# A change to a kernel

A Trainium2 kernel in Tile for eight cores. Each change is traced through the code before it is run; then its result is given, and at the end why.

## The inputs

From the reference program:

~~~python
kernel_name = 'mk_seq_postln_d1_jaxref_r8_7f47a7'
~~~

The reference program's inputs, by name, type and shape, before any split over the cores:

~~~text
L0_attn_x_BSE: bfloat16 [4, 1024, 128]
L0_attn_w_q: bfloat16 [128, 16, 64]
L0_attn_w_k: bfloat16 [128, 16, 64]
L0_attn_w_v: bfloat16 [128, 16, 64]
L0_attn_w_o: bfloat16 [128, 16, 64]
L0_ffn_W_exp: bfloat16 [128, 512]
L0_ffn_b_exp: bfloat16 [512]
L0_ffn_up_weights: bfloat16 [9, 256, 2, 2]
L0_ffn_up_bias: bfloat16 [512]
L0_ffn_down_weights: bfloat16 [9, 256, 2, 2]
L0_ffn_W_con: bfloat16 [512, 128]
L0_ffn_b_con: bfloat16 [128]
L0_ffn_down_bias: bfloat16 [128]
~~~

## The kernel

This version passes the check below.

~~~python
from contextlib import ExitStack
import concourse.bass as bass
from concourse import mybir
from concourse.libnrt import PhysicalAddress, get_dma_mask_from_physical, logical_to_physical_core_id
from concourse.masks import make_identity
BF = mybir.dt.bfloat16
F32 = mybir.dt.float32
I32 = mybir.dt.int32
ALU = mybir.AluOpType
ACT = mybir.ActivationFunctionType
AX = mybir.AxisListType
PSUM = bass.MemoryType.PSUM
EPS = 1e-5
EROOT = (0.03564453125, (128 * EPS) ** 0.5 - 0.03564453125)
RG = [list(range(8))]
def input_shard_spec():
    return {
        "L0_attn_x_BSE": (("core_a", "core_b"), None, None),
        "L0_attn_w_q": (None, "hbm", None),
        "L0_attn_w_k": (None, "hbm", None),
        "L0_attn_w_v": (None, "hbm", None),
        "L0_attn_w_o": (None, "hbm", None),
    }
def kernel(tc, ins, outs):
    nc = tc.nc
    out = outs[0]
    x = ins["L0_attn_x_BSE"]
    with ExitStack() as es:
        cst = es.enter_context(tc.tile_pool(name="cst", bufs=1))
        wrk = es.enter_context(tc.tile_pool(name="wrk", bufs=4))
        ptp = es.enter_context(tc.tile_pool(name="ptp", bufs=6))
        sps = es.enter_context(tc.tile_pool(name="sps", bufs=2, space=PSUM))
        ops = es.enter_context(tc.tile_pool(name="ops", bufs=2, space=PSUM))
        mps = es.enter_context(tc.tile_pool(name="mps", bufs=2, space=PSUM))
        def misc(name="misc", dt=F32):
            nmisc[0] += 1
            early = nmisc[0] <= 12 and nmisc[0] % 2 == 0
            return (ops if early else mps).tile([128, 512] if dt == F32 else [128, 1024], dt, name=name, tag="o" if early else "misc")
        nmisc = [0]
        ident = cst.tile([128, 128], BF, name="ident")
        make_identity(nc, ident[:])
        xk = cst.tile([128, 8, 128], BF, name="xk")
        wq = cst.tile([128, 512], BF, name="wq")
        wk = cst.tile([128, 512], BF, name="wk")
        wv = cst.tile([128, 512], BF, name="wv")
        wo = cst.tile([128, 512], BF, name="wo")
        def load_heads(eng, dst, key):
            eng.dma_start(out=dst[:], in_=ins[key][:, :, :].rearrange("e h k -> e (h k)"))
        nc.sync.dma_start(out=xk[:, 0:2, :], in_=x[0, 0:256, :].rearrange("(p j) d -> p j d", p=128))
        load_heads(nc.scalar, wk, "L0_attn_w_k")
        load_heads(nc.sync, wq, "L0_attn_w_q")
        load_heads(nc.scalar, wv, "L0_attn_w_v")
        nc.sync.dma_start(out=xk[:, 2:8, :], in_=x[0, 256:1024, :].rearrange("(j p) d -> p j d", p=128))
        load_heads(nc.sync, wo, "L0_attn_w_o")
        rank = nc.sync.partition_id()
        pid = nc.partition_id()
        par = pid % 2
        chunk = pid // 2
        other = chunk * 2 + (1 - par)
        nc.scalar.preload_act_table(ACT.Exp)
        wz = cst.tile([128, 128], BF, name="wz")
        nc.vector.memset(wz[:], 0.0)
        va = cst.tile([128, 8, 8, 65], BF, name="va")
        nc.gpsimd.memset(va[:, :, :, 64:65], 1.0)
        bw = [ins["L0_ffn_up_weights"], ins["L0_ffn_down_weights"]]
        wst = [cst.tile([128, 2, 2 ** s * 4], BF, name=f"wst{s}") for s in range(7)]
        for s in range(7):
            r = 2 ** s
            n = 64 // r
            for side in range(2):
                src = bw[side][s, bass.ds(chunk * 64, 64), :, :].rearrange("(n w) a b -> n (w a b)", w=r)
                nc.sync.dma_start(out=wst[s][:, side, :], in_=src.unsqueeze(1).to_broadcast([n, 2 * r, 4 * r]))
        w78 = cst.tile([128, 2, 2, 2, 4], BF, name="w78")
        for side in range(2):
            nc.sync.dma_start(out=w78[:, side, :, :, :].rearrange("p s n w -> p (s n) w"), in_=bw[side][7:9, :, :, :].rearrange("s (n p) a b -> p (s n) (a b)", p=128))
        w7, w8 = w78[:, :, 0, :, :], w78[:, :, 1, :, :]
        wexp = cst.tile([128, 128], BF, name="wexp")
        nc.sync.dma_start(out=wexp[:], in_=ins["L0_ffn_W_exp"][:, bass.ds(chunk * 128, 128)])
        wcon = cst.tile([128, 4, 128], BF, name="wcon")
        nc.sync.dma_start(out=wcon[:], in_=ins["L0_ffn_W_con"][:, :].rearrange("(c p) d -> p c d", p=128))
        bexp = cst.tile([128, 1], BF, name="bexp")
        upb = cst.tile([128, 4], BF, name="upb")
        brow = cst.tile([128, 129], BF, name="brow")
        nc.gpsimd.memset(brow[:], 0.0)
        nc.gpsimd.memset(brow[0:1, 128:129], EROOT[0])
        nc.gpsimd.memset(brow[32:33, 128:129], EROOT[1])
        with nc.allow_non_contiguous_dma(reason="small bias columns"):
            nc.sync.dma_start(out=bexp[:], in_=ins["L0_ffn_b_exp"][bass.ds(chunk * 128, 128)].rearrange("(p o) -> p o", o=1))
            nc.sync.dma_start(out=upb[:], in_=ins["L0_ffn_up_bias"][:].rearrange("(c p) -> p c", p=128))
        nc.sync.dma_start(out=brow[0:1, 0:128], in_=ins["L0_ffn_b_con"][:].rearrange("(o d) -> o d", o=1))
        nc.sync.dma_start(out=brow[1:2, 0:128], in_=ins["L0_ffn_down_bias"][:].rearrange("(o d) -> o d", o=1))
        idx = cst.tile([128, 7], I32, name="idx")
        bit = cst.tile([128, 7], I32, name="bit")
        nc.gpsimd.iota(idx[:], pattern=[[0, 7]], base=0, channel_multiplier=1)
        for s in range(7):
            nc.gpsimd.memset(bit[:, s:s + 1], 2 ** s)
        cent = cst.tile([128, 128], BF, name="cent")
        nc.gpsimd.tensor_scalar(out=cent[:], in0=ident[:], scalar1=1.0, scalar2=-1.0 / 128, op0=ALU.mult, op1=ALU.add)
        hcent = cst.tile([128, 128], BF, name="hcent")
        nc.gpsimd.tensor_scalar(out=hcent[:], in0=ident[:], scalar1=0.5, scalar2=-1.0 / 256, op0=ALU.mult, op1=ALU.add)
        nhalf = cst.tile([128, 4], F32, name="nhalf")
        nc.gpsimd.memset(nhalf[:], -0.5)
        ones2 = cst.tile([128, 128], BF, name="ones2")
        nc.gpsimd.memset(ones2[:], 1.0)
        xT = cst.tile([128, 1024], BF, name="xT")
        qT = cst.tile([128, 4, 1024], BF, name="qT")
        kT = cst.tile([128, 4, 1024], BF, name="kT")
        def evac(eng, dst, src):
            if eng == "a":
                nc.scalar.copy(dst, src)
            else:
                nc.vector.tensor_copy(dst, src)
        def proj_x(t, eng):
            ps = misc("xtp", BF)
            for b in range(2):
                nc.tensor.transpose(ps[:, b * 128:(b + 1) * 128], xk[:, 2 * t + b, :], ident[:])
            xd, xs = xT[:, 256 * t:256 * t + 256], ps[:, 0:256]
            if t == 0:
                xd, xs = xd.rearrange("p (q two) -> p two q", two=2), xs.rearrange("p (two q) -> p two q", two=2)
            evac(eng, xd, xs)
        def proj_qk(t, w, dst, hp0, n, eng):
            ps = misc("qkp")
            for i in range(n):
                hp = hp0 + i
                nc.tensor.matmul(ps[:, i * 256:(i + 1) * 256], lhsT=w[:, hp * 128:(hp + 1) * 128], rhs=xT[:, 256 * t:256 * t + 256], start=True, stop=True)
            evac(eng, dst[:, hp0:hp0 + n, 256 * t:256 * t + 256], ps[:, 0:n * 256].rearrange("p (n q) -> p n q", n=n))
        def proj_v(j, eng):
            ps = misc("vp")
            nc.tensor.matmul(ps[:], lhsT=xT[:, j * 128:(j + 1) * 128], rhs=wv[:], start=True, stop=True)
            evac(eng, va[:, j, :, 0:64], ps[:].rearrange("p (h k) -> p h k", h=8))
        woT = cst.tile([128, 4, 128], BF, name="woT")
        def proj_wo():
            ps = misc("wop")
            for c in range(4):
                nc.tensor.matmul(ps[:, c * 128:(c + 1) * 128], lhsT=wo[:, c * 128:(c + 1) * 128], rhs=cent[:], start=True, stop=True)
            nc.vector.tensor_copy(woT[:].rearrange("p a b -> p (a b)"), ps[:])
        def projections(t):
            e = "v"
            return [
                lambda: proj_x(t, e),
                lambda: proj_qk(t, wq, qT, 0, 2, e),
                lambda: proj_qk(t, wk, kT, 0, 2, e),
                lambda: proj_v(2 * t, e),
                lambda: proj_v(2 * t + 1, e),
                lambda: proj_qk(t, wq, qT, 2, 2, e),
                lambda: proj_qk(t, wk, kT, 2, 2, e),
            ]
        class Unit:
            pass
        units = []
        for t in range(4):
            for hp in range(4):
                order = list(range(t))
                order.insert(0 if t == 1 and hp == 3 else min(t, 1), None)
                for k, jp in enumerate(order):
                    u = Unit()
                    u.t, u.hp, u.jp = t, hp, jp
                    u.diag = jp is None
                    u.first = k == 0
                    u.last = k == t
                    units.append(u)
        def s_mm(u):
            t, hp = u.t, u.hp
            ps = sps.tile([128, 2, 512], F32, name="s", tag="s")
            p = ptp.tile([128, 2, 512], BF, name="pt", tag="pt")
            def mm(dst, hh, j, q0, n):
                r0 = hh * 64
                nc.tensor.matmul(dst, lhsT=kT[r0:r0 + 64, hp, j * 128:(j + 1) * 128], rhs=qT[r0:r0 + 64, hp, q0:q0 + n], start=True, stop=True, skip_group_check=True)
            if u.diag:
                for hh in range(2):
                    mm(ps[:, hh, 0:256], hh, 2 * t, 256 * t, 256)
                for hh in range(2):
                    mm(ps[:, hh, 256:384], hh, 2 * t + 1, 256 * t + 128, 128)
                nc.scalar.activation(p[:, :, 0:384], ps[:, :, 0:384], ACT.Exp, scale=0.125)
                pm = p[:].rearrange("p h (b q) -> p h b q", q=128)[:, :, 0::2, :]
                nc.gpsimd.affine_select(out=pm, in_=pm, pattern=[[0, 2], [0, 2], [1, 128]], compare_op=ALU.is_ge, fill=0.0, base=0, channel_multiplier=-1)
            else:
                for b in range(2):
                    for hh in range(2):
                        mm(ps[:, hh, b * 256:(b + 1) * 256], hh, 2 * u.jp + b, 256 * t, 256)
                nc.scalar.activation(p[:], ps[:], ACT.Exp, scale=0.125)
            u.p = p
        rall = cst.tile([128, 4, 4, 2, 2], F32, name="rall")
        ot = [cst.tile([128, 4, 256], BF, name=f"ot{t}") for t in range(4)]
        obox = {}
        def av_mm(u):
            t, hp = u.t, u.hp
            if u.first:
                obox[(t, hp)] = ops.tile([128, 512], F32, name="o", tag="o")
            o = obox[(t, hp)][:, 0:260].rearrange("p (a b c) -> p a b c", a=2, b=2)
            blocks = []
            for hh in range(2):
                if u.diag:
                    blocks += [(0, hh, 2 * t, 0), (1, hh, 2 * t, 128), (1, hh, 2 * t + 1, 256)]
                else:
                    blocks += [(qt, hh, 2 * u.jp + b, b * 256 + qt * 128) for b in range(2) for qt in range(2)]
            for i, (qt, hh, j, c0) in enumerate(blocks):
                nc.tensor.matmul(o[:, qt, hh, :], lhsT=u.p[:, hh, c0:c0 + 128], rhs=va[:, j, 2 * hp + hh, :], start=(u.first and i == 0), stop=u.last, skip_group_check=True)
            if u.last:
                r = rall[:, t, hp, :, :]
                nc.vector.reciprocal(r, o[:, :, :, 64])
                on = wrk.tile([128, 2, 2, 64], BF, name="on", tag="on")
                nc.vector.tensor_tensor(out=on[:], in0=o[:, :, :, 0:64], in1=r.unsqueeze(3).to_broadcast([128, 2, 2, 64]), op=ALU.mult)
                u.on = on
        def o_transpose(*us):
            ps = misc("otp", BF) if us[0].t < 2 else obox[(us[0].t, us[0].hp)][:, 260:388].bitcast(BF)
            for i, u in enumerate(us):
                for qt in range(2):
                    nc.tensor.transpose(ps[:, i * 256 + qt * 128:i * 256 + (qt + 1) * 128], u.on[:, qt, :, :].rearrange("p h k -> p (h k)"), ident[:])
            t, hp, n = us[0].t, us[0].hp, len(us)
            nc.vector.tensor_copy(ot[t][:, hp:hp + n, :].rearrange("p a b -> p (a b)"), ps[:, 0:n * 256])
        ysend = [cst.tile([128, 128], BF, name=f"ysend{t}") for t in range(4)]
        yrecv = [cst.tile([128, 8, 128], BF, name=f"yrecv{t}") for t in range(3)]
        ylast = cst.tile([128, 128], BF, name="ylast")
        fown = cst.tile([128, 2], BF, name="fown")
        nc.gpsimd.memset(fown[:], 0.0)
        flast = cst.tile([128, 8, 2], BF, name="flast")
        yown = [cst.tile([128, 128], F32, name=f"yown{t}") for t in range(4)]
        pre = [cst.tile([128, 129], F32, name=f"pre{t}") for t in range(4)]
        for t in range(4):
            nc.gpsimd.memset(pre[t][:, 128:129], (128 * EPS) ** 0.5)
        x1T = cst.tile([128, 512], BF, name="x1T")
        fsend = cst.tile([128, 512], BF, name="fsend")
        frecv = cst.tile([128, 8, 512], BF, name="frecv")
        fevery = cst.tile([128, 8, 512], BF, name="fevery")
        fcount = cst.tile([1, 1], I32, name="fcount")
        fm = cst.tile([128, 1], BF, name="fm")
        onec = cst.tile([128, 1], BF, name="onec")
        nc.gpsimd.memset(onec[:], 1.0)
        wsend = cst.tile([128, 260], BF, name="wsend")
        nc.gpsimd.memset(wsend[:], 0.0)
        wall = cst.tile([128, 8, 260], BF, name="wall")
        uall = cst.tile([128, 8, 130], BF, name="uall")
        every = [cst.tile([128, 8, 128], BF, name=f"every{t}") for t in range(4)]
        for t in range(4):
            nc.vector.memset(every[t][:], 0.0)
        class Norm:
            def __init__(self, srcs):
                n = self.n = len(srcs)
                self.srcs = srcs
                self.st = wrk.tile([128, n, 6], F32, name="st", tag=f"st{n}")
                self.mv = wrk.tile([128, n, 2], F32, name="mv", tag=f"mv{n}")
                self.ve = wrk.tile([128, n], F32, name="ve", tag=f"ve{n}")
                self.rs = wrk.tile([128, n], F32, name="rs", tag=f"rs{n}")
            def stats(self, i):
                nc.vector.bn_stats(out=self.st[:, i, :], in_=self.srcs[i])
            def aggr(self, i):
                nc.vector.bn_aggr(out=self.mv[:, i, :], in_=self.st[:, i, :])
            def rstd(self):
                nc.vector.tensor_scalar_add(self.ve[:], self.mv[:, :, 1], EPS)
                nc.gpsimd.tensor_tensor(self.rs[:], self.ve[:], nhalf[:, 0:self.n], op=ALU.pow)
            def apply(self, i, dst):
                nc.vector.tensor_scalar(out=dst, in0=self.srcs[i], scalar1=self.mv[:, i, 0:1], scalar2=self.rs[:, i:i + 1], op0=ALU.subtract, op1=ALU.mult)
        class CNorm:
            def __init__(self, srcs):
                n = self.n = len(srcs)
                self.srcs = srcs
                self.sq = wrk.tile([128, n], F32, name="sq", tag=f"sq{n}")
                self.rs = wrk.tile([128, n], F32, name="rs", tag=f"rs{n}")
            def square(self, i, on_act):
                if on_act:
                    junk = wrk.tile([128, 129], BF, name="junk", tag="junka")
                    nc.scalar.activation(junk[:], self.srcs[i], ACT.Square, accum_out=self.sq[:, i:i + 1])
                else:
                    junk = wrk.tile([128, 129], BF, name="junk", tag="junkv")
                    nc.vector.scalar_tensor_tensor(out=junk[:], in0=self.srcs[i], scalar=1.0, in1=self.srcs[i], op0=ALU.mult, op1=ALU.mult, accum_out=self.sq[:, i:i + 1])
            def rstd(self):
                nc.gpsimd.tensor_tensor(self.rs[:], self.sq[:], nhalf[:, 0:self.n], op=ALU.pow)
            def apply(self, i, dst):
                nc.vector.tensor_scalar(out=dst, in0=self.srcs[i][:, 0:128], scalar1=self.rs[:, i:i + 1], scalar2=128 ** 0.5, op0=ALU.mult, op1=ALU.mult)
        def ln_stats(srcs):
            a = Norm(srcs)
            for i in range(a.n):
                a.stats(i)
            for i in range(a.n):
                a.aggr(i)
            a.rstd()
            return a
        def ln_apply(a, dsts):
            for i, d in enumerate(dsts):
                a.apply(i, d)
        with tc.collective(replica_groups=RG, shared_outs=[wall[:], uall[:]] + [b[:] for b in yrecv[:3]] + [e[:] for e in every] + [frecv[:], fevery[:], ylast[:], flast[:]], sems=11) as cc:
            def bcast(dst, src, k):
                inc = cc.remote_dma_broadcast_einops(dst[:], src[:], remote_sem=cc.sems[k], repeat="R p f -> S p R f")
                cc.wait_inc(cc.sems[k], inc, acquire=[dst[:]])
            def route(arm, rank):
                phys = logical_to_physical_core_id(arm.logical - arm.logical % 8 + rank, arm.node_id_4)
                pa = PhysicalAddress.from_phys(phys, node_id=arm.node_id_4)
                return dict(pid=pa.pnc, routing_id=pa.rid, dma_engine_mask=get_dma_mask_from_physical(int(arm) % 128, phys))
            def arrivals(arm, ranks):
                me = int(arm) % 128
                base = arm.logical - arm.logical % 8
                return sum(get_dma_mask_from_physical(logical_to_physical_core_id(base + r, arm.node_id_4), me).bit_count() for r in ranks)
            def y_mm(y, t, hp):
                for qt in range(2):
                    yq = y[:, qt * 128:(qt + 1) * 128]
                    if hp is None:
                        lh = xT[:, 256 * t:256 * t + 256].rearrange("p (q two) -> p two q", two=2)[:, qt, :]
                        nc.tensor.matmul(yq, lhsT=lh, rhs=hcent[:], start=(qt == 0), stop=False, skip_group_check=True)
                    else:
                        lh = ot[t][:, hp, :].rearrange("p (q two) -> p two q", two=2)[:, qt, :]
                        nc.tensor.matmul(yq, lhsT=lh, rhs=woT[:, hp, :], start=False, stop=(hp == 3), skip_group_check=True)
            def finish_t(t):
                y = misc("y")
                y_mm(y, t, None)
                for hp in range(4):
                    y_mm(y, t, hp)
                send_t(t, y)
                nc.vector.tensor_copy(yown[t][:], y[:, bass.ds(par * 128, 128)])
            def flags():
                rf = rall[:].rearrange("p t a b c -> p (t a b c)")
                g1 = wrk.tile([128, 64], F32, name="g1", tag="g1")
                g2 = wrk.tile([128, 64], F32, name="g2", tag="g2")
                nc.vector.tensor_scalar(out=g1[:], in0=rf, scalar1=1e-30, scalar2=None, op0=ALU.is_ge)
                nc.vector.scalar_tensor_tensor(out=g2[:], in0=rf, scalar=1e30, in1=g1[:], op0=ALU.is_le, op1=ALU.mult)
                nc.vector.tensor_reduce(out=fown[:, 0:1], in_=g2[:], axis=AX.X, op=ALU.min)
            def send_t(t, y):
                nc.vector.tensor_copy(ysend[t][:], y[:, bass.ds((1 - par) * 128, 128)])
                yinc.append(cc.remote_dma_broadcast_einops(yrecv[t][:], ysend[t][:], remote_sem=cc.sems[0], repeat="R p f -> S p R f"))
            def swap_last(y):
                nc.vector.tensor_copy(ysend[3][:], y[:, bass.ds((1 - par) * 128, 128)])
                nc.vector.tensor_copy(yown[3][:], y[:, bass.ds(par * 128, 128)])
                for arm in tc.SwitchCoreId([mybir.EngineType.Pool]):
                    peer = arm.logical % 8 ^ 1
                    cc.remote_dma(ylast[:], ysend[3][:], remote_sem=cc.sems[1], **route(arm, peer))
                    cc.wait_inc(cc.sems[1], arrivals(arm, [peer]), acquire=[ylast[:]])
                flags()
                bcast(flast, fown, 7)
            def recv_last():
                nc.vector.tensor_tensor(out=pre[3][:, 0:128], in0=yown[3][:], in1=ylast[:], op=ALU.add)
            yinc = []
            def arrive():
                cc.wait_inc(cc.sems[0], sum(yinc), acquire=[b[:] for b in yrecv])
            def recv_t(t):
                nc.vector.tensor_tensor(out=pre[t][:, 0:128], in0=yown[t][:], in1=yrecv[t][:, bass.ds(other, 1), :].rearrange("p o d -> p (o d)"), op=ALU.add)
            def store(t, eng):
                ov = out[:, :, :].rearrange("b (t p two) d -> t p b (two d)", t=4, two=2)
                eng.dma_start(out=ov[t], in_=every[t][:].rearrange("p (b two) d -> p b (two d)", two=2))
            n1 = {}
            def norm1_stats():
                a = n1[0] = CNorm([pre[t][:] for t in range(3)])
                for t in range(3):
                    a.square(t, False)
                a.rstd()
            def count_flags():
                ps = misc("cnt")
                nc.tensor.matmul(ps[0:1, 0:1], lhsT=fm[:], rhs=onec[:], start=True, stop=True)
                nc.vector.tensor_copy(fcount[:], ps[0:1, 0:1])
            def exact_attention():
                qrow = cst.tile([128, 1], F32, name="qrow")
                krow = cst.tile([128, 1024], F32, name="krow")
                pen = cst.tile([128, 2, 1024], F32, name="pen")
                sf = cst.tile([128, 1024], F32, name="sf")
                pf = cst.tile([128, 1024], BF, name="pf")
                ptf = cst.tile([128, 8, 128], BF, name="ptf")
                qs = cst.tile([128, 256], BF, name="qs")
                ks = cst.tile([128, 1024], BF, name="ks")
                vs = cst.tile([128, 8, 2, 64], BF, name="vs")
                ws = cst.tile([128, 128], BF, name="ws")
                xs = cst.tile([128, 256], BF, name="xs")
                onf = cst.tile([128, 2, 64], BF, name="onf")
                otf = cst.tile([128, 128], BF, name="otf")
                yall = cst.tile([128, 4, 2, 128], F32, name="yall")
                sc = cst.tile([128, 4], F32, name="sc")
                ya = cst.tile([128, 4, 128], F32, name="ya")
                gf = cst.tile([128, 4, 512], BF, name="gf")
                gs = cst.tile([128, 5, 128], BF, name="gs")
                ofa = cst.tile([128, 512], BF, name="ofa")
                nc.gpsimd.iota(krow[:], pattern=[[1, 1024]], base=0, channel_multiplier=0, allow_small_or_imprecise_dtypes=True)
                nc.gpsimd.iota(qrow[:], pattern=[[0, 1]], base=0, channel_multiplier=2, allow_small_or_imprecise_dtypes=True)
                def rows(ap, qt):
                    return ap.rearrange("p (q two) -> p two q", two=2)[:, qt, :]
                for ti in range(4):
                    nc.vector.tensor_copy(xs[:], xT[:, bass.ds(ti * 256, 256)])
                    for qt in range(2):
                        y = misc("yf")
                        nc.tensor.matmul(y[:, 0:128], lhsT=rows(xs[:], qt), rhs=hcent[:], start=True, stop=True)
                        nc.vector.tensor_copy(yall[:, bass.ds(ti, 1), qt, :].rearrange("p o d -> p (o d)"), y[:, 0:128])
                        nc.vector.tensor_scalar(out=pen[:, qt, :], in0=krow[:], scalar1=qrow[:], scalar2=-3e38, op0=ALU.is_gt, op1=ALU.mult)
                        nc.vector.tensor_scalar(out=qrow[:], in0=qrow[:], scalar1=float(1 if qt == 0 else 255), scalar2=None, op0=ALU.add)
                    for hi in range(4):
                        nc.vector.tensor_copy(qs[:], qT[:, bass.ds(hi, 1), bass.ds(ti * 256, 256)].rearrange("p o q -> p (o q)"))
                        nc.vector.tensor_copy(ks[:], kT[:, bass.ds(hi, 1), :].rearrange("p o q -> p (o q)"))
                        nc.gpsimd.tensor_copy(vs[:], va[:, :, bass.ds(hi * 2, 2), 0:64])
                        nc.vector.tensor_copy(ws[:], woT[:, bass.ds(hi, 1), :].rearrange("p o q -> p (o q)"))
                        for qt in range(2):
                            for hh in range(2):
                                r0 = hh * 64
                                ps = sps.tile([128, 2, 512], F32, name="s", tag="s")
                                for b in range(2):
                                    nc.tensor.matmul(ps[:, b, :], lhsT=rows(qs[r0:r0 + 64, :], qt), rhs=ks[r0:r0 + 64, b * 512:(b + 1) * 512], start=True, stop=True)
                                nc.vector.tensor_tensor(out=sf[:], in0=ps[:].rearrange("p a b -> p (a b)"), in1=pen[:, qt, :], op=ALU.add)
                                nc.vector.tensor_reduce(out=sc[:, 0:1], in_=sf[:], axis=AX.X, op=ALU.max)
                                nc.vector.tensor_scalar(out=sc[:, 1:2], in0=sc[:, 0:1], scalar1=-0.125, scalar2=None, op0=ALU.mult)
                                nc.scalar.activation(pf[:], sf[:], ACT.Exp, scale=0.125, bias=sc[:, 1:2], accum_out=sc[:, 2:3])
                                nc.vector.reciprocal(sc[:, 3:4], sc[:, 2:3])
                                pp = misc("ptp", BF)
                                for j in range(8):
                                    nc.tensor.transpose(pp[:, j * 128:(j + 1) * 128], pf[:, j * 128:(j + 1) * 128], ident[:])
                                nc.vector.tensor_copy(ptf[:].rearrange("p j q -> p (j q)"), pp[:])
                                po = misc("po")
                                for j in range(8):
                                    nc.tensor.matmul(po[:, 0:64], lhsT=ptf[:, j, :], rhs=vs[:, j, hh, :], start=(j == 0), stop=(j == 7))
                                nc.vector.tensor_scalar(out=onf[:, hh, :], in0=po[:, 0:64], scalar1=sc[:, 3:4], scalar2=None, op0=ALU.mult)
                            pt = misc("otf", BF)
                            nc.tensor.transpose(pt[:, 0:128], onf[:].rearrange("p h k -> p (h k)"), ident[:])
                            nc.vector.tensor_copy(otf[:], pt[:, 0:128])
                            y = misc("yf")
                            nc.tensor.matmul(y[:, 0:128], lhsT=otf[:], rhs=ws[:], start=True, stop=True)
                            yd = yall[:, bass.ds(ti, 1), qt, :].rearrange("p o d -> p (o d)")
                            nc.vector.tensor_tensor(out=yd, in0=y[:, 0:128], in1=yd, op=ALU.add)
                nc.vector.tensor_copy(fsend[:].rearrange("p (t d) -> p t d", t=4), yall[:, :, bass.ds(1 - par, 1), :].rearrange("p t o d -> p t (o d)"))
                bcast(frecv, fsend, 9)
                nc.vector.tensor_tensor(
                    out=ya[:],
                    in0=yall[:, :, bass.ds(par, 1), :].rearrange("p t o d -> p t (o d)"),
                    in1=frecv[:, bass.ds(other, 1), :].rearrange("p o (t d) -> p t (o d)", t=4),
                    op=ALU.add,
                )
                for ti in range(4):
                    src = ya[:, bass.ds(ti, 1), :].rearrange("p o d -> p (o d)")
                    x1b = wrk.tile([128, 128], BF, name="x1b", tag="x1b")
                    ln_apply(ln_stats([src]), [x1b[:]])
                    ps = misc("x1p", BF)
                    nc.tensor.transpose(ps[:, 0:128], x1b[:], ident[:])
                    nc.vector.tensor_copy(x1T[:, bass.ds(ti * 128, 128)], ps[:, 0:128])
                for b in range(4):
                    ps = misc("fup")
                    nc.tensor.matmul(ps[:], lhsT=uall[:, 2 * b, 0:128], rhs=x1T[:], start=True, stop=True)
                    nc.scalar.activation(gf[:, b, :], ps[:], ACT.Gelu, bias=uall[:, 2 * b, 128:129])
                for ti in range(4):
                    nc.vector.tensor_copy(gs[:, 0:4, :], gf[:, :, bass.ds(ti * 128, 128)])
                    nc.vector.tensor_copy(gs[:, 4, :], x1T[:, bass.ds(ti * 128, 128)])
                    z = misc("zf")[:, 0:128]
                    nc.tensor.matmul(z, lhsT=ones2[:], rhs=brow[:, 0:128], start=True, stop=False)
                    nc.tensor.matmul(z, lhsT=gs[:, 4, :], rhs=cent[:], start=False, stop=False)
                    for b in range(4):
                        nc.tensor.matmul(z, lhsT=gs[:, b, :], rhs=wall[:, 2 * b, 130:258], start=False, stop=(b == 3))
                    ln_apply(ln_stats([z]), [ofa[:, bass.ds(ti * 128, 128)]])
                bcast(fevery, ofa, 10)
                for t in range(4):
                    nc.vector.tensor_copy(every[t][:], fevery[:, :, t * 128:(t + 1) * 128])
                    store(t, nc.gpsimd)
            def norm1_apply(a):
                x1 = wrk.tile([128, a.n, 128], BF, name="x1b", tag=f"x1b{a.n}")
                for i in range(a.n):
                    a.apply(i, x1[:, i, :])
                a.x1 = x1
            def norm1_tr(a, t):
                ps = misc("x1p", BF)
                for i in range(a.n):
                    nc.tensor.transpose(ps[:, i * 128:(i + 1) * 128], a.x1[:, i, :], ident[:])
                nc.vector.tensor_copy(x1T[:, t * 128:(t + a.n) * 128], ps[:, 0:a.n * 128])
            kk = cst.tile([128, 2, 2, 2, 2, 2], F32, name="kk")
            prep = {}
            def ffn_prep_pool():
                eng = nc.gpsimd
                m1 = cst.tile([128, 7], F32, name="m1")
                m0 = cst.tile([128, 7], F32, name="m0")
                nc.vector.tensor_tensor(out=bit[:], in0=idx[:], in1=bit[:], op=ALU.bitwise_and)
                nc.vector.tensor_scalar(out=m1[:], in0=bit[:], scalar1=1, scalar2=None, op0=ALU.is_ge)
                nc.vector.tensor_scalar(out=m0[:], in0=bit[:], scalar1=1, scalar2=None, op0=ALU.is_lt)
                yield
                tcur = None
                for s in range(7):
                    r = 2 ** s
                    w4 = wst[s][:].rearrange("p a (w o i) -> p a o w i", o=2, i=2)
                    sel = cst.tile([128, 2, 2, r], F32, name=f"sel{s}")
                    sel1 = cst.tile([128, 2, 2, r], F32, name=f"selb{s}")
                    eng.tensor_tensor(sel[:], w4[:, :, :, :, 0], m0[:, s:s + 1].unsqueeze(2).unsqueeze(3).to_broadcast([128, 2, 2, r]), op=ALU.mult)
                    if s > 4:
                        yield
                    eng.tensor_tensor(sel1[:], w4[:, :, :, :, 1], m1[:, s:s + 1].unsqueeze(2).unsqueeze(3).to_broadcast([128, 2, 2, r]), op=ALU.mult)
                    if s > 2:
                        yield
                    eng.tensor_tensor(sel[:], sel[:], sel1[:], op=ALU.add)
                    if s > 5:
                        yield
                    if tcur is None:
                        tcur = sel[:].rearrange("p a o w -> p a (o w)")
                    else:
                        tn = cst.tile([128, 2, 2, r], BF if s == 6 else F32, name=f"tn{s}")
                        for o in range(2):
                            eng.tensor_tensor(tn[:, :, o, :], tcur, sel[:, :, o, :], op=ALU.mult)
                        tcur = tn[:].rearrange("p a o w -> p a (o w)")
                    yield
                prep["M"] = tcur
            wet = cst.tile([128, 129], BF, name="wet")
            kc = cst.tile([128, 4], F32, name="kc")
            xa = cst.tile([128, 128], F32, name="xa")
            xb = cst.tile([128, 128], BF, name="xb")
            xc = cst.tile([128, 128], F32, name="xc")
            mT = cst.tile([128, 128], BF, name="mT")
            wmean = cst.tile([128, 1], F32, name="wmean")
            bmean = cst.tile([128, 1], F32, name="bmean")
            def center_bias():
                nc.vector.tensor_reduce(out=bmean[:], in_=brow[:, 0:128], axis=AX.X, op=ALU.add)
                nc.vector.tensor_scalar(out=bmean[:], in0=bmean[:], scalar1=1.0 / 128, scalar2=None, op0=ALU.mult)
                nc.vector.tensor_scalar(out=brow[:, 0:128], in0=brow[:, 0:128], scalar1=bmean[:], scalar2=None, op0=ALU.subtract)
            def ffn_kk():
                for side in range(2):
                    for o8 in range(2):
                        a7 = w7[:, side, :, :].rearrange("p i8 (o7 i7) -> p o7 i8 i7", o7=2)
                        a8 = w8[:, side, :, o8 * 2:o8 * 2 + 2].unsqueeze(3).to_broadcast([128, 2, 2, 2])
                        nc.gpsimd.tensor_tensor(kk[:, side, o8, :, :, :], a7, a8, op=ALU.mult)
                kv = kk[:].rearrange("p a b c d e -> p a (b c) (d e)")
                nc.gpsimd.tensor_copy(kc[:].unsqueeze(2), kv[:, 1, :, bass.ds(chunk, 1)])
            def ffn_wet():
                ps = misc("wet", BF)
                nc.tensor.transpose(ps[:, 0:128], wexp[:], ident[:])
                nc.vector.tensor_copy(wet[:, 0:128], ps[:, 0:128])
                nc.vector.tensor_copy(wet[:, 128:129], bexp[:])
            def ffn_x(co):
                if co == 0:
                    nc.gpsimd.tensor_tensor(xa[:], wcon[:, 0, :], kc[:, 0:1].to_broadcast([128, 128]), op=ALU.mult)
                else:
                    dst = xb if co == 3 else xa
                    nc.gpsimd.tensor_tensor(xc[:], wcon[:, co, :], kc[:, co:co + 1].to_broadcast([128, 128]), op=ALU.mult)
                    nc.gpsimd.tensor_tensor(dst[:], xa[:], xc[:], op=ALU.add)
            def ffn_mT():
                ps = misc("mTp", BF)
                nc.tensor.transpose(ps[:, 0:128], prep["M"][:, 1, :], ident[:])
                nc.vector.tensor_copy(mT[:], ps[:, 0:128])
            def ffn_prep_send():
                ps = misc("yp")
                nc.tensor.matmul(ps[:, 0:129], lhsT=prep["M"][:, 0, :], rhs=wet[:], start=True, stop=True, skip_group_check=True)
                nc.tensor.matmul(ps[:, 130:258], lhsT=mT[:], rhs=xb[:], start=True, stop=True, skip_group_check=True)
                nc.vector.tensor_copy(wsend[:, 0:129], ps[:, 0:129])
                nc.vector.tensor_reduce(out=wmean[:], in_=ps[:, 130:258], axis=AX.X, op=ALU.add)
                nc.vector.tensor_scalar(out=wmean[:], in0=wmean[:], scalar1=1.0 / 128, scalar2=None, op0=ALU.mult)
                nc.vector.tensor_scalar(out=wsend[:, 130:258], in0=ps[:, 130:258], scalar1=wmean[:], scalar2=None, op0=ALU.subtract)
                bcast(wall, wsend, 6)
            dg = cst.tile([128, 4, 128], BF, name="dg")
            usend = cst.tile([128, 130], BF, name="usend")
            kown = cst.tile([128, 4], F32, name="kown")
            nc.gpsimd.memset(usend[:], 0.0)
            upo = cst.tile([128, 1], BF, name="upo")
            tb = cst.tile([128, 4], F32, name="tb")
            tb2 = cst.tile([128, 1], F32, name="tb2")
            def ffn_prep_dg():
                kv = kk[:].rearrange("p a b c d e -> p a (b c) (d e)")
                nc.vector.tensor_copy(kown[:].unsqueeze(1), kv[:, 0, bass.ds(chunk, 1), :])
                nc.vector.tensor_copy(upo[:], upb[:, bass.ds(chunk, 1)])
                for ci in range(4):
                    nc.vector.tensor_scalar(out=dg[:, ci, :], in0=ident[:], scalar1=kown[:, ci:ci + 1], scalar2=None, op0=ALU.mult)
            def ffn_up_send():
                wpair = wall[:].rearrange("p (c two) f -> p c two f", two=2)[:, :, 0, :]
                ps = misc("wupp")
                for ci in range(4):
                    nc.tensor.matmul(ps[:, 0:128], lhsT=wall[:, 2 * ci, 0:128], rhs=dg[:, ci, :], start=(ci == 0), stop=(ci == 3))
                nc.vector.tensor_tensor(out=tb[:], in0=kown[:], in1=wpair[:, :, 128], op=ALU.mult)
                nc.vector.tensor_copy(usend[:, 0:128], ps[:, 0:128])
                nc.vector.reduce_sum(out=tb2[:], in_=tb[:], axis=AX.X)
                nc.vector.tensor_tensor(out=usend[:, 128:129], in0=tb2[:], in1=upo[:], op=ALU.add)
                bcast(uall, usend, 8)
            def up_bias(b0, n, ps):
                w = uall[:].rearrange("p (c two) f -> p c two f", two=2)[:, b0:b0 + n, 0, 128:129].to_broadcast([128, n, ps.shape[-1] // n])
                nc.tensor.matmul(ps, lhsT=ident[:], rhs=w, start=True, stop=False, skip_group_check=True)
            def up(b, ps, x1, first):
                nc.tensor.matmul(ps, lhsT=uall[:, 2 * b, 0:128], rhs=x1, start=first, stop=True, skip_group_check=True)
            def down(z, g, t):
                nc.tensor.matmul(z, lhsT=ones2[:], rhs=brow[:], start=True, stop=False, skip_group_check=True)
                z = z[:, 0:128]
                nc.tensor.matmul(z, lhsT=x1T[:, t * 128:(t + 1) * 128], rhs=cent[:], start=False, stop=False, skip_group_check=True)
                for b in range(4):
                    nc.tensor.matmul(z, lhsT=g[:, b * 128:(b + 1) * 128], rhs=wall[:, 2 * b, 130:258], start=False, stop=(b == 3), skip_group_check=True)
            def ship(ts):
                for arm in tc.SwitchCoreId([mybir.EngineType.Pool]):
                    r = arm.logical % 8
                    for t in ts:
                        if r:
                            cc.remote_dma(every[t][:, r, :], every[t][:, 0, :], remote_sem=cc.sems[2 + t], **route(arm, 0))
                        else:
                            cc.wait_inc(cc.sems[2 + t], arrivals(arm, range(1, 8)), acquire=[every[t][:, 1:8, :]])
            events = {}
            def later(step, *fs):
                events.setdefault(step, []).extend(fs)
            def warm(n):
                for _ in range(n):
                    nc.tensor.matmul(wps[:, 0, 0:128], lhsT=wz[:], rhs=wz[:], start=True, stop=True, skip_group_check=True)
            LAG = 3
            ENG = {mybir.EngineType.PE, mybir.EngineType.Activation, mybir.EngineType.DVE, mybir.EngineType.Pool}
            with tc.manual_schedule(engines=ENG):
                gen = ffn_prep_pool()
                done = []
                wps = sps.tile([128, 2, 512], F32, name="s", tag="s")
                A, V = "a", "v"
                warm(18)
                proj_x(0, V)
                warm(4)
                proj_qk(0, wk, kT, 0, 1, V)
                proj_qk(0, wq, qT, 0, 1, A)
                proj_qk(0, wq, qT, 1, 1, A)
                proj_qk(0, wk, kT, 1, 1, V)
                next(gen)
                later(0, lambda: proj_qk(0, wq, qT, 2, 2, A), lambda: proj_qk(0, wk, kT, 2, 2, V))
                later(1, lambda: proj_x(1, V), lambda: proj_v(0, V))
                later(2, lambda: proj_qk(1, wk, kT, 0, 1, V), lambda: proj_v(1, A), lambda: proj_qk(1, wq, qT, 0, 1, V))
                later(3, lambda: proj_qk(1, wk, kT, 1, 1, V), lambda: proj_qk(1, wq, qT, 1, 1, A))
                later(4, lambda: proj_v(2, V))
                later(5, lambda: proj_v(3, A))
                later(6, lambda: proj_qk(1, wq, qT, 2, 2, A))
                later(7, lambda: proj_qk(1, wk, kT, 2, 2, V))
                later(8, lambda: proj_x(2, V))
                later(9, lambda: proj_qk(2, wq, qT, 0, 2, A))
                later(10, lambda: proj_qk(2, wk, kT, 0, 2, V))
                later(2, proj_wo)
                later(12, lambda: proj_v(4, V))
                later(14, lambda: proj_v(5, V))
                later(15, lambda: proj_qk(2, wq, qT, 2, 2, V))
                later(16, lambda: proj_qk(2, wk, kT, 2, 2, V))
                later(16, ffn_kk)
                later(17, lambda: finish_t(0))
                later(19, lambda: proj_x(3, V))
                later(19, lambda: ffn_x(0))
                later(20, lambda: proj_qk(3, wq, qT, 0, 2, V))
                later(20, lambda: ffn_x(1))
                later(21, lambda: ffn_x(2))
                later(21, ffn_prep_dg)
                later(22, lambda: proj_qk(3, wk, kT, 0, 2, V))
                later(22, lambda: ffn_x(3))
                later(23, ffn_wet)
                later(23, ffn_mT)
                later(24, lambda: proj_v(6, V))
                later(26, lambda: proj_v(7, V))
                later(26, lambda: finish_t(1))
                later(27, ffn_prep_send)
                later(28, lambda: proj_qk(3, wq, qT, 2, 2, V))
                later(29, lambda: proj_qk(3, wk, kT, 2, 2, V))
                later(30, lambda: finish_t(2))
                later(33, center_bias)
                later(33, ffn_up_send)
                later(34, arrive, lambda: [recv_t(t) for t in range(3)], norm1_stats)
                later(36, lambda: norm1_apply(n1[0]))
                later(39, lambda: norm1_tr(n1[0], 0))
                ylst = []
                def start_last():
                    ylst.append(misc("y"))
                    y_mm(ylst[0], 3, None)
                    for hp in range(2):
                        y_mm(ylst[0], 3, hp)
                later(38, start_last)
                for k in range(3, 24):
                    later(k, lambda: next(gen, None))
                pairs = (31,18,28,11,)
                for i in range(len(units)):
                    if i not in pairs:
                        s_mm(units[i])
                    if i + 1 in pairs:
                        s_mm(units[i + 1])
                    if i >= LAG:
                        av_mm(units[i - LAG])
                    for f in events.pop(i, []):
                        f()
                    if i >= LAG + 2 and units[i - LAG - 2].last:
                        done.append(units[i - LAG - 2])
                        if done[-1].t > 1 or len(done) == 2:
                            o_transpose(*done)
                            done.clear()
                assert not events, sorted(events)
                gt = [cst.tile([128, 512], BF, name=f"gt{t}") for t in range(4)]
                n = len(units)
                def up_t(t, ps):
                    for b in range(4):
                        up(b, ps[:, b * 128:(b + 1) * 128], x1T[:, t * 128:(t + 1) * 128], False)
                def gelu(g, ps):
                    nc.scalar.activation(g, ps, ACT.Gelu)
                av_mm(units[n - 3])
                o_transpose(units[n - 5])
                av_mm(units[n - 2])
                nc.scalar.preload_act_table(ACT.Gelu)
                s1 = sps.tile([128, 2, 512], F32, name="s", tag="s")
                av_mm(units[n - 1])
                s2 = sps.tile([128, 2, 512], F32, name="s", tag="s")
                y = ylst[0]
                y_mm(y, 3, 2)
                up_bias(0, 4, s1[:, 0, :])
                up_t(0, s1[:, 0, :])
                gelu(gt[0][:], s1[:, 0, :])
                o_transpose(units[n - 1])
                up_bias(0, 4, s2[:, 0, :])
                y_mm(y, 3, 3)
                swap_last(y)
                up_t(1, s2[:, 0, :])
                gelu(gt[1][:], s2[:, 0, :])
                up_bias(0, 4, s1[:, 1, :])
                up_t(2, s1[:, 1, :])
                gelu(gt[2][:], s1[:, 1, :])
                zs = []
                for t in range(2):
                    zs.append(ops.tile([128, 512], F32, name="z", tag="o")[:, 0:129])
                    down(zs[t], gt[t], t)
                zs.append(misc("z")[:, 0:129])
                down(zs[2], gt[2], 2)
                a2 = CNorm(zs[0:2])
                a2.square(0, True)
                a2.square(1, True)
                a22 = CNorm(zs[2:3])
                a22.square(0, True)
                recv_last()
                a1 = CNorm([pre[3][:]])
                a1.square(0, False)
                a1.rstd()
                a2.rstd()
                a22.rstd()
                s3 = sps.tile([128, 2, 512], F32, name="s", tag="s")
                for h in range(2):
                    up_bias(2 * h, 2, s3[:, h, 0:256])
                wps = sps.tile([128, 2, 512], F32, name="s", tag="s")
                warm(10)
                norm1_apply(a1)
                norm1_tr(a1, 3)
                for b in range(4):
                    up(b, s3[:, b // 2, b % 2 * 128:(b % 2 + 1) * 128], x1T[:, 384:512], False)
                for h in range(2):
                    gelu(gt[3][:, h * 256:(h + 1) * 256], s3[:, h, 0:256])
                for t in range(2):
                    a2.apply(t, every[t][:, 0, :])
                a22.apply(0, every[2][:, 0, :])
                ship(range(3))
                nc.vector.tensor_reduce(out=fm[:], in_=flast[:, :, 0], axis=AX.X, op=ALU.min)
                z3 = ops.tile([128, 512], F32, name="z", tag="o")
                down(z3[:, 0:129], gt[3], 3)
                count_flags()
                a3 = CNorm([z3[:, 0:129]])
                a3.square(0, True)
                a3.rstd()
                a3.apply(0, every[3][:, 0, :])
                ship([3])
            with tc.If(rank == 0):
                for t in range(4):
                    store(t, nc.sync)
            okv = nc.values_load(fcount[0:1, 0:1], engines=ENG, min_val=0, max_val=128)
            with tc.If(okv < 128, preferred_fallthrough_block=False):
                exact_attention()
~~~

## The check

Each version is built for the chip and then run in the instruction-level simulator with its race detector on. The run must end, and the outputs must be finite and agree with the reference within bounds. A version can fail by a data race, a semaphore race, a deadlock, NaN or inf, wrong values, a read of memory that it has not written, or a refusal by the build. The simulator fills memory that was never written with NaN and refuses most reads of bytes that still belong to an earlier tile. Tile gives a tile its slot at its first write; tiles of one tag take their slots in the order in which the code first writes them, while other ready work may be reordered; a deadlock over slots is found when the kernel is built.

## Change 1, to the kernel above

~~~diff
--- before.py
+++ after.py
@@ -639,7 +639,7 @@
                     y_mm(ylst[0], 3, None)
                     for hp in range(2):
                         y_mm(ylst[0], 3, hp)
-                later(38, start_last)
+                later(36, start_last)
                 for k in range(3, 24):
                     later(k, lambda: next(gen, None))
                 pairs = (31,18,28,11,)
~~~

### Trace

1. The diff has one hunk. `later(38, start_last)` becomes `later(36, start_last)`. The callback takes a PSUM tile with `misc("y")` (pool `mps`, tag "misc", 2 slots), then calls `y_mm` with `hp` None, 0 and 1. These read `xT`, `hcent`, `ot[3][:, 0, :]`, `ot[3][:, 1, :]` and `woT`. No semaphore, shape or index is edited; only the place in program order moves.

2. Unit numbering. `order` has t+1 entries for each of the four `hp` values, so t=0 gives 4 units (0-3), t=1 gives 8 (4-11), t=2 gives 12 (12-23) and t=3 gives 16 (24-39). For t=3, `u.last` holds at k == 3: unit 27 for hp 0, 31 for hp 1, 35 for hp 2 and 39 for hp 3.

3. The slot question: does the earlier `misc("y")` starve tag "misc"? Well over 12 misc calls precede it, so `nmisc[0] <= 12` is false and it comes from `mps`. Nearby users of the tag are `ffn_up_send` at step 33 (one tile, "wupp") and `norm1_tr` at 39 ("x1p"). `o_transpose` with t of 2 or 3 uses `obox[...]` columns 260:388, not misc. No misc tile is created at 34, 35, 37 or 38, so the order of tag allocations is still wupp, y, x1p. The y tile stays live until `swap_last`, and x1p and the later "z" rotate through the other slot, as before. No cycle over slots arises here.

4. Operands of the `None` pass. `xT[:, 768:1024]` is written by `proj_x(3, V)` at step 19, and `hcent` is built in the setup. Both precede step 36. `woT` is written by `proj_wo` at step 2. These close.

5. Who writes `ot[3]`? The only writer is `o_transpose`, by `nc.vector.tensor_copy(ot[t][:, hp:hp + n, :]...)`. In the loop it runs under `if i >= LAG + 2 and units[i - LAG - 2].last`, so a last unit u is transposed at i = u + 5. For `done[-1].t > 1` it fires at once with a single unit.
   - hp 0: unit 27, at i = 32.
   - hp 1: unit 31, at i = 36.
   - hp 2: unit 35 would be i = 40, beyond the loop, and is the explicit `o_transpose(units[n - 5])`.

6. Could the `pairs = (31,18,28,11,)` reordering bring hp 1 forward? At i = 30, `s_mm(units[31])` is issued early, but `av_mm(units[i - LAG])` for unit 31 still runs at i = 34, and the `o_transpose` condition depends only on i. It does not move.

7. Order inside iteration i = 36. The body runs `s_mm(units[36])`, then `av_mm(units[33])`, then `for f in events.pop(i, []): f()`, and only afterwards the `if ... .last` block with `o_transpose`. At 36 the events are `norm1_apply` (registered first), then `start_last`. So `y_mm(ylst[0], 3, 1)` is traced before the copy that fills `ot[3][:, 1, :]`. At the old step 38 that copy was two iterations earlier.

8. Does anything order the read after the write anyway? The calls lie inside `tc.manual_schedule(engines=ENG)` with PE and DVE included. Tile derives dependencies from access history in traced order. The matmul finds no earlier writer of `ot[3][:, 1, :]`; the later copy becomes a write-after-read, held behind the matmul. The dependency therefore points the wrong way, and it is not an unordered race.

9. What is in those bytes? `ot` tiles come from `cst` with `bufs=1` and their own names `ot{t}`, with no memset among the printed lines. The hp 0 slice holds data from i = 32. The hp 1 slice, 256 bf16 columns (512 bytes per partition), has never been written. The two matmuls of `y_mm(y, 3, 1)`, qt 0 and 1, take strided halves of it as `lhsT`. They read NaN fill and accumulate it with `start=False` into y columns 0:256.

10. Downstream, `swap_last` copies y into `ysend[3]` and `yown[3]`, so the damage reaches `pre[3]` and the t = 3 output. `flags()` inspects only `rall`, so the flag test does not examine this y.

11. Weighing: slots, `xT`, `woT` and hp 0 close. The remaining fault is certain on every schedule, because program order itself places the read of `ot[3][:, 1, :]` before its sole writer. The read of unwritten memory is met first; NaN in y is its consequence. The forecast is a failure by reading never-written memory.

Verdict before the run: it reads memory that it has not written, or goes out of bounds (chance of passing: 3 in 100).

### Result

The version read memory that it had not written, or went out of bounds.

~~~text
concourse.bass_interp.WorkerFailure: Worker process crashed during simulation: 1 (exit code 1), 2 (exit code 1), 3 (exit code 1), 4 (exit code 1), 6 (exit code 1), 7 (exit code 1), 8 (exit code 1)
Worker 1 raised RuntimeError: Attempt to read data for sbuf tensor ot3_206 (id: 41) accessed memory that's uninitialized
(The other workers' errors are in this exception's `raised`, and on stderr.)
~~~

## Trying a fix

Steps 5, 7 and 9 of the trace already found this fault. The message's `ot3_206` is the tile `ot[3]`, and the unwritten bytes are its hp 1 slice, read by `start_last` at step 36. The repair must trace only that slice's `y_mm` after the copy; step 37 is the first that does.

~~~diff
--- before.py
+++ after.py
@@ -638,7 +638,7 @@
                     ylst.append(misc("y"))
                     y_mm(ylst[0], 3, None)
-                    for hp in range(2):
-                        y_mm(ylst[0], 3, hp)
+                    y_mm(ylst[0], 3, 0)
                 later(36, start_last)
+                later(37, lambda: y_mm(ylst[0], 3, 1))
                 for k in range(3, 24):
                     later(k, lambda: next(gen, None))
~~~

At 36 the callback reads only `xT`, `hcent`, `woT` and the hp 0 slice, copied at 32. The hp 1 matmuls at 37 follow the copy of 36, so a dependency on it is recorded. Each `y_mm` still adds once, hp 1 before hp 2, with one start in the bank. Tag "misc" keeps its order wupp, y, x1p, z. The longer-held slot is the only new risk, and nothing asks for a third tile meanwhile, so a pass is very likely. Chance of passing: 95 in 100.

The patched version passed the check.

The run confirms that the hp 1 pass at 37 and the tag order with y at 36 pass the check; the patched version was not run on a chip. The patch cures the fault, since the read now follows its copy in program order. It gives up one part of the change: the two hp 1 matmuls come one step after the rest. The hp 2 and hp 3 passes already follow their `o_transpose` calls, so no other place needs mending.

## Why change 1 failed

The rule that decides the case comes from the code's program order and from the check, which refuses a read of unwritten memory. No dependency rescues the read, because the slice's only write comes later in the traced program. The original 38 protected these lines by standing two iterations after the copy.

A chip would be harmed too (not run): by the code, the matmuls would add products of leftover SBUF bytes into y.

The trace in hindsight. The forecast was right. Step 7 decided it, after steps 2 and 5 had placed unit 31's transpose at i = 36. The message confirms the tile that step 9 named and settles that the read is refused before the NaN of steps 9 and 10 could reach an output. It does not name the reading instruction; the code's order, and a patched version that moves only the hp 1 pass from 36 to 37, leave the hp 1 matmuls as the reader. Step 3's slot question was put to the test as well: the patched version still takes y at 36, with the tag order wupp, y, x1p, and it passed.

To carry over. When a callback's step number in such an unrolled schedule is lowered, find the iteration that writes each slice it reads, and, if it is the same iteration, check whether the loop body runs the callback before or after that write.
